# A change to a kernel

A Trainium2 kernel in raw Bass. Each change is traced through the code before it is run; then its result is given, and at the end why.

## The inputs

From the reference program:

~~~python
kernel_name = 'mk_hybrid_d1_jaxref_r8_0df43d'
~~~

The reference program's inputs, by name, type and shape:

~~~text
L0_attn_a_hidden_states: float32 [2, 2048, 128]
L0_attn_a_router_w: float32 [128, 4]
L0_attn_a_router_b: float32 [4]
L0_attn_a_ln_g: float32 [4, 128]
L0_attn_a_ln_b: float32 [4, 128]
L0_attn_a_m_win: float32 [128, 512]
L0_attn_a_m_conv: float32 [4, 256]
L0_attn_a_m_alog: float32 [256]
L0_attn_a_m_wbc: float32 [256, 128]
L0_attn_a_m_wdt: float32 [256]
L0_attn_a_m_dtb: float32 [256]
L0_attn_a_m_dskip: float32 [256]
L0_attn_a_m_wout: float32 [256, 128]
L0_attn_a_tc_theta: float32 []
L0_attn_a_tc_w: float32 [128, 128]
L0_attn_a_tc_b: float32 [128]
L0_attn_a_w_q: float32 [128, 128]
L0_attn_a_w_k: float32 [128, 128]
L0_attn_a_w_v: float32 [128, 128]
L0_attn_a_w_o: float32 [128, 128]
L0_attn_a_wlam_conv: float32 [4, 128]
L0_attn_a_moe_wg: float32 [128, 8]
L0_attn_a_moe_w1: float32 [8, 128, 512]
L0_attn_a_moe_b1: float32 [8, 512]
L0_attn_a_moe_w2: float32 [8, 512, 128]
L0_attn_a_moe_b2: float32 [8, 128]
L0_attn_b_W_q: float32 [128, 128]
L0_attn_b_b_q: float32 [128]
L0_attn_b_W_k: float32 [128, 128]
L0_attn_b_b_k: float32 [128]
L0_attn_b_W_v: float32 [128, 128]
L0_attn_b_b_v: float32 [128]
L0_attn_b_W_o: float32 [128, 128]
L0_attn_b_b_o: float32 [128]
L0_ffn_Wq: float32 [128, 1024]
L0_ffn_bq: float32 [1024]
L0_ffn_Wk: float32 [128, 1024]
L0_ffn_bk: float32 [1024]
L0_ffn_Wv: float32 [128, 1024]
L0_ffn_bv: float32 [1024]
L0_ffn_Wr: float32 [128, 16]
L0_ffn_br: float32 [16]
L0_ffn_Wo: float32 [256, 128]
L0_ffn_bo: float32 [128]
~~~

## The kernel

This version passes the check below. Parts that the changes do not touch are left out, as marked.

~~~python
from contextlib import ExitStack
import numpy as np
import concourse.bass as bass
from concourse import mybir
from concourse.alu_op_type import AluOpType as ALU
F32, BF16, I32 = mybir.dt.float32, mybir.dt.bfloat16, mybir.dt.int32
ACT = mybir.ActivationFunctionType
X = mybir.AxisListType.X
P = 128
D = 128
BANK = 512
NEG_LOG = 7
# ... lines 13 to 15 left out
        self.sem, self.base, self.events = sem, base, list(events)
# ... lines 17 to 20 left out
    def up(self, *event):
        assert self.events[self.raised] == event, (self.events[self.raised], event)
        self.raised += 1
        return self.sem, 1
class Loads:
    def __init__(self, sem, name, totals):
        self.sem, self.name, self.totals = sem, name, totals
        self.count = totals.get(name, 0)
    def one(self):
        self.count += 16
        self.totals[self.name] = self.count
        return self.sem, 16
    def all(self):
        return self.sem, self.count
# ... lines 35 to 41 left out
    half = P // 2
# ... lines 43 to 60 left out
    before = (o < h).astype(np.float32).reshape(1, 256)
# ... lines 62 to 70 left out
def build(nc, a, out, shape, phases=("M", "C", "D", "E", "F", "E2")):
    NB, S, _ = shape
    NT = S // P
    R = NB * NT
    T, V, A, G, SP = nc.tensor, nc.vector, nc.scalar, nc.gpsimd, nc.sync
    ctx = ExitStack()
    with ctx:
# ... lines 78 to 82 left out
        def signal(name, events):
            events = [e if isinstance(e, tuple) else (e,) for e in events]
            base = totals.get(name, 0)
            totals[name] = base + len(events)
            return Signal(semaphore(name), base, events)
        def loads(name):
            return Loads(semaphore(name), name, totals)
        def sb(stack, name, shp, dt=F32):
            return stack.enter_context(nc.sbuf_tensor(name, shp, dt))
        counts = {"dve_step": 0, "act_step": 0, "pool_step": 0}
        def vstep(ins):
            ins.then_inc(semaphore("dve_step"), 1)
            counts["dve_step"] += 1
            V.wait_ge(semaphore("dve_step"), counts["dve_step"])
        def gstep(ins):
            ins.then_inc(semaphore("pool_step"), 1)
            counts["pool_step"] += 1
            G.wait_ge(semaphore("pool_step"), counts["pool_step"])
# ... lines 101 to 110 left out
        psum = ctx.enter_context(nc.psum_tensor("psum", [P, 8, BANK], F32))
        bank = lambda k: psum[:, k, :]
        two = lambda k: psum[:, k:k + 2, :].rearrange("p b n -> p (b n)")
        res = sb(ctx, "residual", [P, R, D])
        hid = sb(ctx, "hidden", [P, R, D])
        norm = sb(ctx, "normed", [P, NT, D])
        chans = sb(ctx, "normed_channels", [P, NB, PAD + S])
        ident = sb(ctx, "ident", [P, P])
        identb = sb(ctx, "ident_bf16", [P, P], BF16)
# ... lines 120 to 144 left out
        def dve_norm(ph, src, dst, b, eps, j=None):
# ... lines 146 to 199 left out
        xt = a["hidden_states"].rearrange("b (i p) d -> p (b i) d", p=P)
# ... lines 201 to 210 left out
        def phase_M():
            DI = a["m_conv"].shape[1]
# ... lines 213 to 215 left out
            W = P // NB
# ... lines 217 to 219 left out
            NG = S // BANK
# ... lines 221 to 223 left out
            with ExitStack() as st:
# ... lines 225 to 259 left out
                shift = sb(st, "m_ln_shift", [P, R])
# ... lines 261 to 268 left out
                cs = sb(st, "tc_cos_sin", [P, 2])
# ... lines 270 to 279 left out
                half = lambda b: slice(W * b, W * b + W)
                mix = psum[:, 4:8, :].rearrange("p b (l n) -> p (b l) n", l=2)
                token = lambda n: (n // 4 % NB) * NT + 4 * (n // (4 * NB)) + n % 4
                part = ((0, 4 * NB), (4 * NB, R))
# ... lines 284 to 292 left out
                spread = signal("router_mean_spread", bs)
# ... lines 294 to 302 left out
                exped = signal("m_dt_exp", qs)
# ... lines 304 to 313 left out
                paired = signal("pieces_made", ks)
# ... lines 315 to 480 left out
                def pe_mix(i):
# ... lines 482 to 488 left out
                    slot = lambda l, b: bank(4 + l // 2)[half(b), (l % 2) * DI:(l % 2 + 1) * DI]
# ... lines 490 to 805 left out
                def act_front(i, j):
                    s = i % 2
                    pair = bank(ring_bank("sum", i, j)).rearrange("p (l n) -> p l n", l=2)
# ... lines 809 to 827 left out
                def act_y(i):
# ... lines 829 to 831 left out
                    A.copy(yT[:, :, :, half(i % 2)], misc_bank("y", i)[:, 0:C2 * P].rearrange("p (c b t) -> p c b t", c=C2, b=NB)).then_inc(*yT_done.up(i))
# ... lines 833 to 836 left out
                def act():
                    act_std("H", h_rs, 0)
                    act_std("M", n_rs, 0)
                    A.wait_ge(*ld.all())
# ... lines 841 to 852 left out
                    for i in ks:
# ... lines 854 to 879 left out
                        if i == 3:
                            A.wait_ge(*angle(0))
                            A.activation(cs[:, 0:1], tau[:, :], ACT.Sin)
                            A.activation(cs[:, 1:2], th[:, :], ACT.Sin).then_inc(*sines.up(0))
# ... lines 884 to 919 left out
                def pool():
                    G.wait_ge(*ld.all())
# ... lines 922 to 936 left out
                    pool_t(NG - 1)
                    leave(G)
                sp()
                pe()
# ... lines 941 to 947 stand in the diff
            HB = NH // 4
            MR = NG * HD
            INV = 0.7071067811865476
            SC = 1.0 / float(np.sqrt(HD))
            with ExitStack() as st:
                wqkv = sb(st, "w_qkv", [P, 3 * D])
                wo = sb(st, "w_o", [P, D])
# ... lines 955 to 1025 stand in the diff
                ld = loads("phase_loads")
                bs = range(NB)
                at = lambda kind: [s[1:] for s in seq if s[0] == kind]
                pair = lambda k, n: [(*e, m) for e in at(k) for m in range(n)]
                scaled = signal("wl_pool_ready", range(1))
                summed = signal("wl_sums_made", bs)
# ... lines 1032 to 1045 stand in the diff
                second_pass = signal("wl_shifted", at("exp"))
                exped = signal("exp_done", at("exp"))
                quads = [(b, g, kt) for b, g in rounds_c for kt in range(CT)]
                valued = signal("valued", [(*q, j) for q in quads for j in range(2)])
                oc_done = signal("out_copied", rounds_c)
                o_turned = signal("out_turned", pair("norm", 2))
                o_done = signal("wl_o_done", pair("norm", 2))
                wo_made = signal("made", [(b, j) for b in bs for j in range(2)])
                wo_read = signal("wl_out_read", [(b, j) for b in bs for j in range(2)])
                conved = signal("out_done", bs)
                y_turned = signal("y_turned", [(b, g) for b in bs for g in range(4)])
# ... lines 1057 to 1063 stand in the diff
                        SP.dma_start(wqkv[:, j * D:(j + 1) * D], a[n]).then_inc(*ld.one())
                    SP.dma_start(wo[:, :], a["w_o"]).then_inc(*ld.one())
                    with nc.allow_non_contiguous_dma("4 taps, a gain and a bias for each channel"):
# ... lines 1067 to 1072 stand in the diff
                    if old is not None:
                        kind, u = old[0], old[1:]
                        if kind == "turn":
                            T.wait_ge(*ch_dve("C", u[0], 2 * u[1]))
                            T.wait_ge(*ch_act("C", u[0], 2 * u[1] + 1))
                        elif kind == "co":
                            T.wait_ge(*ch_dve("Co", u[0], 0))
# ... lines 1080 to 1094 stand in the diff
                    if j == 0:
                        T.wait_ge(*ln_out("C", b))
                    for n in range(2):
                        pe_turn_group("C", b, 2 * j + n, bk + n, norm)
                def pe_qkv(b, j):
                    bk = pe_slot("qkv", b, j)
                    if j == 0:
                        T.wait_ge(*ld.all())
                        T.wait_ge(*summed(b))
# ... lines 1104 to 1145 stand in the diff
                        T.wait_ge(*exped(b, g, kt, 3))
                        if kt == 0 and round_at[b, g]:
                            T.wait_ge(*oc_done(*rounds_c[round_at[b, g] - 1]))
                    for hh in range(4):
                        n = unit_at[b, g, kt, hh] % 8
                        last = T.matmul(bank(6 + j)[32 * hh:32 * hh + HD + 1, :], vp[b][:, kt, 4 * g + hh, :],
                                        prob[:, n, j * BANK:(j + 1) * BANK], start=(kt == 0), stop=(kt == CT - 1),
                                        skip_group_check=True, tile_position=(0, 32 * hh))
                    last.then_inc(*valued.up(b, g, kt, j))
# ... lines 1155 to 1162 left out
                def pe_co(b):
                    T.wait_ge(*o_done(b, HB - 1, 1))
# ... lines 1165 to 1167 left out
                def pe_wo(b):
# ... lines 1169 to 1171 left out
                    for j in range(2):
                        T.matmul(bank(bk + j), wo[:, :], oT[:, j * BANK:(j + 1) * BANK], start=True, stop=True).then_inc(*wo_made.up(b, j))
                def pe_yt(b, j):
                    T.wait_ge(*conved(b))
                    bk = pe_slot("yt", b, j)
# ... lines 1177 to 1181 left out
                def pe():
                    enter(T)
                    for kind, *u in seq:
                        if kind == "turn":
# ... lines 1186 to 1197 stand in the diff
                            for half in range(2):
                                pe_av(*u, CT - 1, half)
                        elif kind == "norm":
                            pe_norm(*u)
                        elif kind == "co":
                            pe_co(*u)
                        elif kind == "wo":
                            pe_wo(*u)
# ... lines 1206 to 1233 stand in the diff
                    e.wait_ge(*ch_act("C", b, 3))
# ... lines 1235 to 1250 stand in the diff
                def dve_shift(b, g):
# ... lines 1252 to 1262 stand in the diff
                    if round_at[b, g]:
                        V.wait_ge(*o_turned(*rounds_c[round_at[b, g] - 1], 1))
                    V.tensor_copy(oc[:, :], two(6)).then_inc(*oc_done.up(b, g))
                def dve_norm_c(b, g):
                    if b and g == 0:
                        V.wait_ge(*ch_turned("Co", b - 1, 1))
                    for q4 in range(2):
                        V.wait_ge(*o_turned(b, g, q4))
                        v4 = bank(slot("norm", b, g) + q4).rearrange("p (q h x) -> p q h x", q=4, h=4)
                        vstep(V.reciprocal(rr[:, 4 * q4:4 * q4 + 4, :], v4[:, :, :, HD]))
# ... lines 1273 to 1277 left out
                def dve_co(b):
                    if b + 1 < NB:
                        V.wait_ge(*projected(b + 1, CT - 1))
                    dve_channels("Co", b, 0, slot("co", b), oT[:, 0:BANK])
                def dve_wo(b):
# ... lines 1283 to 1286 left out
                    for j in range(2):
                        V.wait_ge(*wo_made(b, j))
                        dj = dT[b][:, j * BANK:(j + 1) * BANK]
                        V.tensor_tensor(yv[:, j * BANK:(j + 1) * BANK, 0], bank(slot("wo", b) + j), dj, ALU.add)
                        V.tensor_tensor(yv[:, j * BANK:(j + 1) * BANK, 1], bank(slot("wo", b) + j), dj, ALU.subtract).then_inc(*wo_read.up(b, j))
# ... lines 1292 to 1303 left out
                def dve_yt(b, j):
# ... lines 1305 to 1308 left out
                        last = V.scalar_tensor_tensor(h, bank(slot("yt", b, j) + n).rearrange("p (q n) -> p q n", q=4), mask[:, b, 2:3], h, ALU.mult, ALU.add)
                    last.then_inc(*y_added.up(b, j))
                def dve():
# ... lines 1312 to 1314 left out
                    for kind, *u in seq:
                        if kind == "ln":
                            next(lns[u[0]], None)
                            if u == [0, 4]:
                                V.wait_ge(*ld.all())
                                V.tensor_scalar(gain[:, :], gain[:, :], INV, None, ALU.mult).then_inc(*scaled.up(0))
                                vstep(V.tensor_scalar(cw[:, :], cw[:, :], INV, None, ALU.mult))
                        elif kind == "turn":
                            dve_channels_c(u[0], 2 * u[1], slot("turn", *u))
                        elif kind == "haar" and u[0] == 0:
# ... lines 1325 to 1338 stand in the diff
                            dve_fin(*u)
                        elif kind == "norm":
                            dve_norm_c(*u)
                        elif kind == "co":
                            dve_co(*u)
                        elif kind == "wo":
# ... lines 1345 to 1347 left out
                        elif kind == "yt":
                            dve_yt(*u)
                    leave(V)
                def act_turn(b, j):
# ... lines 1352 to 1354 left out
                    A.activation(chan(b, g), bank(slot("turn", b, j) + 1), ACT.Identity, bias=gain[:, 1:2], scale=gain[:, 0:1]).then_inc(*ch_act.up("C", b, g))
                def act_qkv(b, j):
                    for i in (2 * j, 2 * j + 1):
                        g, q = i // 4, i % 4
                        if b and q == 0:
                            A.wait_ge(*parted(b - 1, g, 2))
# ... lines 1361 to 1372 stand in the diff
                    if n >= 8 and n % 4 == 0:
                        A.wait_ge(*valued(*quads[n // 4 - 2], 1))
                    A.activation(prob[:, n % 8, :], two(slot("exp", *u)), ACT.Exp, scale=SC).then_inc(*exped.up(*u))
                def act():
                    enter(A)
                    for kind, *u in seq:
                        if kind == "std":
                            act_norm("C", *u)
                        elif kind == "turn":
# ... lines 1382 to 1393 stand in the diff
                            act_channels("Co", *u, 1, slot("co", *u) + 1, oT[:, BANK:2 * BANK])
# ... lines 1395 to 1402 stand in the diff
                    for kind, *u in seq:
                        if kind == "haar" and u[0]:
# ... lines 1405 to 1416 stand in the diff
                dve()
                act()
# ... lines 1419 to 1422 left out
        def front_E(tag):
            fr = fronts[tag] = Front()
            fr.stack = st = ExitStack()
            NHE, HDE, NA = 16, 64, 4
            NPAIR = NA // 2
# ... lines 1428 to 1431 left out
            wo = buf("wo", [P, NPAIR, D])
# ... lines 1433 to 1440 left out
            bv = buf("bv", [P, NB, NA, HDE])
# ... lines 1442 to 1458 left out
            def sp_first():
                SP.dma_start(wr[:, :], a["Wr"]).then_inc(*ld.one())
                SP.dma_start(br[:, :], a["br"].rearrange("(o n) -> o n", o=1)).then_inc(*ld.one())
                SP.dma_start(wo[:, :, :], a["Wo"].rearrange("(j p) d -> p j d", p=P)).then_inc(*ld.one())
# ... lines 1463 to 1465 left out
            def sp_heads(b):
                SP.wait_ge(*chosen(b))
                for j in range(NA):
# ... lines 1469 to 1480 left out
                    SP.dma_start(bv[:, b, j, :], wide(a["bv"][at].rearrange("(o n) -> o n", o=1), 0, P)).then_inc(*sel.one())
# ... lines 1482 to 1485 left out
            def pe_dist(b, bk):
                T.wait_ge(*pool_(b))
                if b == 0:
                    T.wait_ge(*ld.all())
                T.matmul(bank(bk)[0:1, 0:NHE], pooled[:, :], wr[:, :], start=True, stop=True).then_inc(*dist.up(b))
            def dve_choose(b, bank_of):
# ... lines 1492 to 1501 left out
                if b == 0:
                    V.wait_ge(*ld.all())
# ... lines 1504 to 1568 left out
        def phase_D():
# ... lines 1570 to 1576 left out
            exped = signal("logits_exp", range(NB))
            fr = front_E("E")
            with ExitStack() as st:
# ... lines 1580 to 1589 left out
                gall = sb(st, "moe_gates_on_all", [P, 2, E_, BANK])
# ... lines 1591 to 1594 left out
                hbuf = sb(st, "moe_h", [P, 2, FT, BANK])
                yT = sb(st, "moe_yT", [P, 2, BANK])
# ... lines 1597 to 1603 stand in the diff
                units = [(b, g, e) for b, g in groups for e in range(E_)]
                NU, NGR = len(units), len(groups)
# ... lines 1606 to 1653 left out
                def sp():
# ... lines 1655 to 1663 left out
                    for k, (b, g) in enumerate(groups):
                        if g == 0:
                            SP.wait_ge(*g_copied(b))
                            SP.dma_start(spill[b].rearrange("e (i p) -> (e i) p", p=P), grow[:, :]).then_inc(*spilled.one())
                            SP.wait_ge(*spilled.all())
                            SP.dma_start(g8[:, b, :], spill[b]).then_inc(*few.one())
                        if k >= 2:
                            SP.wait_ge(*scaled((k - 1) * E_ - 1, FT - 1))
                        for half in range(2):
# ... lines 1673 to 1679 stand in the diff
                def pe_route(b):
                    for _ in range(FIRST_CH):
                        yield
                    T.wait_ge(*ln_out("D", b))
                    for g in range(4):
                        pe_turn_group("D", b, g, pe_late("ch", b, g), norm)
# ... lines 1686 to 1689 left out
                    if b == 0:
                        T.wait_ge(*ld.all())
# ... lines 1692 to 1700 left out
                def pe_down(n):
# ... lines 1702 to 1704 left out
                    if e == 0:
                        if k >= 2:
                            T.wait_ge(*y_copied(k - 2))
                        if g == 0:
                            T.wait_ge(few.sem, 16 * (b + 1))
# ... lines 1710 to 1720 left out
                def pe():
# ... lines 1722 to 1725 left out
                    for n, (b, g, e) in enumerate(units):
# ... lines 1727 to 1729 left out
                        if n < E_:
                            T.wait_ge(*ldw[e].all())
# ... lines 1732 to 1750 left out
                def dve_route(b):
# ... lines 1752 to 1761 left out
                    if b == 0:
                        V.wait_ge(*ld.all())
# ... lines 1764 to 1777 left out
                    V.tensor_tensor(lg[:, :, :], lg[:, :, :], col(mx), ALU.subtract).then_inc(*shifted.up(b))
                    yield
                    yield
                    V.wait_ge(*exped(b))
# ... lines 1782 to 1793 left out
                    if b:
                        V.wait_ge(spilled.sem, 16 * b)
# ... lines 1796 to 1802 left out
                def dve_finish(k):
                    b, g = groups[k]
                    V.wait_ge(*y_turned(k))
                    h = hid[:, b * NT + 4 * g:b * NT + 4 * g + 4, :].rearrange("p q n -> p (q n)")
# ... lines 1807 to 1814 stand in the diff
                    enter(V)
                    for _ in dve_route(0):
# ... lines 1817 to 1834 left out
                def act_route(b):
# ... lines 1836 to 1847 left out
                    A.activation(lg[:, :, :], lg[:, :, :], ACT.Exp).then_inc(*exped.up(b))
                    yield
                def act():
# ... lines 1851 to 1853 left out
                    A.wait_ge(*ld.all())
# ... lines 1855 to 1872 left out
                def pool():
                    enter(G)
                    for n, (b, g, e) in enumerate(units):
                        k = n // E_
                        if e % (E_ // 2) == 0:
                            G.wait_ge(spread[k % 2][e // (E_ // 2)].sem, 16 * (k // 2 + 1))
# ... lines 1879 to 1888 left out
        def phase_E(tag):
            fr = fronts[tag]
            NHE, HDE, NA, NPAIR = fr.NHE, fr.HDE, fr.NA, fr.NPAIR
            SC = 1.0 / float(np.sqrt(HDE))
            NPIECE, NQK = 12, 8
            with ExitStack() as st:
# ... lines 1895 to 1907 left out
                NP_ = len(fr.duos)
                units = [(n, i, h) for n in range(NP_) for i in range(NT) for h in range(2)]
                NU = len(units)
# ... lines 1911 to 1914 left out
                qk = [(n, m) for n in range(NP_) for m in range(NQK)]
# ... lines 1916 to 1922 left out
                maxed = signal("max_done", range(NU))
                exped = signal("exp_done", [(u, f) for u in range(NU) for f in range(2)])
                turned = signal("ffn_p_turned", [(u, g) for u in range(NU) for g in range(2)])
# ... lines 1926 to 1971 left out
                def sp_swap(n):
# ... lines 1973 to 1976 left out
                    for m in range(NQK):
                        kind, g, _ = qk_pieces[m]
                        if kind == "q":
                            SP.wait_ge(*qk_done(n, m))
                            cs = slice(g * BANK, (g + 1) * BANK)
# ... lines 1982 to 2014 left out
                def pe_scores(u):
# ... lines 2016 to 2021 left out
                    for f in range(2):
                        if u:
                            T.wait_ge(*exped(u - 1, f))
                        for jj in range(2):
                            half = slice(64 * jj, 64 * jj + 64)
                            last = T.matmul(bank(2 * f + jj), (q if jj == h else q_sw)[half, w, qs], k2[half, w, h, f, :], start=True, stop=True)
                        last.then_inc(*scored.up(u, f))
                def pe_turn(u, g):
# ... lines 2030 to 2035 left out
                    for q in range(8):
                        kt = 8 * g + q
                        for r in range(2):
                            half = slice(64 * r, 64 * r + 64)
# ... lines 2040 to 2256 left out
        def phase_F():
            HID = a["W_q"].shape[1]
            NH, HD = 16, HID // 16
            TERMS = [(i, j) for i in range(3) for j in range(3) if i + j < 4]
            ROWS = len(TERMS) * HD
            of_q = [slice(3 * i, min(3 * i + 3, 8)) for i in range(3)]
            of_k = [slice(j, 8, 3) for j in range(3)]
            STEPS = 2 * NH
            fr = front_E("E2")
            with ExitStack() as st:
                w = sb(st, "d_w", [P, 3 * HID])
                bias = sb(st, "d_b", [P, 3, HID])
                wo = sb(st, "d_wo", [P, HID])
                bo = sb(st, "d_bo", [P, HID])
                qkv = sb(st, "d_qkv", [P, 3, 3 * HID])
                rest = sb(st, "d_rest", [P, 2 * HID])
                part = sb(st, "d_parts", [P, 3, 2 * HID], BF16)
                uq = sb(st, "d_q_rows", [P, 2, NH // 2, 2, len(TERMS), HD], BF16)
                uk = sb(st, "d_k_rows", [P, 2, NH, 2, len(TERMS), HD], BF16)
                qT = sb(st, "d_qT", [2 * ROWS, 2, NH * P // 2], BF16)
                kT = sb(st, "d_kT", [2 * ROWS, 2, NH * P], BF16)
# ... lines 2278 to 2294 left out
                q_turned, k_turned = loads("diag_q_turned"), loads("diag_k_turned")
                q_before, k_before = q_turned.count, k_turned.count
                q_rows = lambda t: (q_turned.sem, q_before + 16 * (t + 1))
                k_rows = lambda t: (k_turned.sem, k_before + 16 * (t + 1))
                scored = signal("scored", range(R * STEPS))
                maxed = signal("max_done", range(R * STEPS))
# ... lines 2301 to 2353 left out
                def sp_rows(t):
                    s = t % 2
                    for spread, rows, done, u, dst in ((q_spread, q_rows, q_turned, uq, qT), (k_spread, k_rows, k_turned, uk, kT)):
                        SP.wait_ge(*spread(t))
                        if t >= 2:
                            SP.wait_ge(*scored((t - 1) * STEPS - 1))
                        if t:
                            SP.wait_ge(*q_rows(t - 1))
                            SP.wait_ge(*k_rows(t - 1))
                        if done is k_turned:
                            SP.wait_ge(*q_rows(t))
                        SP.dma_start_transpose(dst[:, s, :].rearrange("p (h n) -> p h n", n=P),
                                               u[:, s].rearrange("p h r n x -> p (h r n x)")).then_inc(*done.one())
# ... lines 2367 to 2388 left out
                def pe_score(t, n):
# ... lines 2390 to 2393 left out
                    for jj in range(2):
                        half = slice(ROWS * jj, ROWS * jj + ROWS)
# ... lines 2396 to 2469 left out
                    V.tensor_copy(oT[:, :], bank(side_bank("turn", t))[:, 0:P]).then_inc(*o_copied.up(t))
# ... lines 2471 to 2534 left out
                def pool_prep(t):
# ... lines 2536 to 2545 left out
                    for g in range(3):
                        for r in range(2):
                            rows = uq[:, s, :, r, of_q[g], :]
# ... lines 2549 to 2551 left out
                    for g in range(3):
                        for r in range(2):
                            rows = uk[:, s, :, r, of_k[g], :]
# ... lines 2555 to 2633 left out
~~~

## The check

Each version is built for the chip and then run in the instruction-level simulator with its race detector on. The run must end, and the outputs must be finite and agree with the reference within bounds. A version can fail by a data race, a semaphore race, a deadlock, NaN or inf, wrong values, a read of memory that it has not written, or a refusal by the build. The simulator fills memory that was never written with NaN and refuses most reads of bytes that still belong to an earlier tile. The race detector takes semaphore waits and drains, with what follows from them, as order. Queue order serves between TensorE's matmuls and transposes, except in the row-tile case below; on another engine it does not order a compute instruction's write after an earlier compute instruction's read, whatever the distance. It also counts as data races, when nothing orders them, two engines on one PSUM bank and 32-partition quadrant, reads included; two matmuls from different row tiles of one tiling mode into one bank and quadrant; and two Pool instructions in which different Q7 cores both read or both write the same 16 partitions, the cores being counted from each operand's start partition. A wait on an engine's compute instruction covers its earlier compute instructions. Most reads of SBUF or PSUM bytes last written under another tensor's name are refused, padding included.

## Change 1, to the kernel above

~~~diff
--- before.py
+++ after.py
@@ -941,7 +941,7 @@
                 dve()
                 act()
                 pool()
-        NG, HD, NH, ROWS, PITCH = 9, 8, 16, 75, 76
+        NG, HD, NH, ROWS = 9, 8, 16, 75
         def phase_C():
             B2 = S // 2
             CT = B2 // P
@@ -955,71 +955,62 @@
                 cw = sb(st, "wlam_conv", [P, 4])
                 gain = sb(st, "wl_gain", [P, 2])
                 aT = sb(st, "wl_sum", [P, B2])
-                dT0 = sb(st, "wl_diff", [P, B2])
+                dT = [sb(st, f"wl_diff_{b}", [P, B2]) for b in range(NB)]
                 qf = sb(st, "wl_q", [P, 2, 4, 2 * D])
-                part = sb(st, "wl_parts", [P, 2, 3, 4, 2 * D], BF16)
-                uq = sb(st, "wl_q_rows", [P, CT, NH, PITCH], BF16)
-                uk = sb(st, "wl_k_rows", [P, CT, NH, PITCH], BF16)
-                qT = sb(st, "wl_qT", [ROWS, 8, B2], BF16)
-                kT = sb(st, "wl_kT", [ROWS, 8, B2], BF16)
-                vp0 = sb(st, "wl_v", [P, CT, NH, HD + 1])
+                part = sb(st, "wl_parts", [P, 3, CT, 2 * D], BF16)
+                uq = sb(st, "wl_q_rows", [P, 2, 4, CT, P], BF16)
+                uk = sb(st, "wl_k_rows", [P, 4, CT, P], BF16)
+                qT = sb(st, "wl_qT", [P, 8, B2], BF16)
+                kT = sb(st, "wl_kT", [P, 8, B2], BF16)
+                vp = [sb(st, f"wl_v_{b}", [P, CT, NH, HD + 1]) for b in range(NB)]
                 negm = sb(st, "wl_negmax", [P, CT, NH])
                 mrest = sb(st, "wl_negmax_rest", [P, CT, 4])
                 prob = sb(st, "wl_p", [P, 8, 2 * BANK])
                 oc = sb(st, "wl_oT", [P, 2 * BANK])
                 rr = sb(st, "wl_recip", [P, CT, 4])
                 otok = sb(st, "wl_o", [P, CT, D])
-                spare = res[:, :, :].rearrange("p r n -> p (r n)")
-                dT = [dT0[:, :], spare[:, 0:B2]]
-                vp = [vp0[:, :, :, :], spare[:, B2:B2 + CT * NH * (HD + 1)].rearrange("p (t h x) -> p t h x", t=CT, h=NH)]
                 oT = aT
                 cv = norm[:, :, :].rearrange("p i n -> p (i n)")
                 seq = []
                 front = lambda b: {
                     "ln": [("ln", b, k) for k in range(5)] + [("std", b)] + [("ln", b, k) for k in range(5, 10)],
                     "qkv": [("turn", b, 0), ("turn", b, 1), ("haar", b)] + [("qkv", b, j) for j in range(CT // 2)],
-                    "part": [("part", b, g) for g in range(2)],
-                    "k": [("spread", b, "k", g) for g in range(2)],
-                    "q": [("spread", b, "q", g) for g in range(2)]}
-                def maxes(b, g):
-                    items = []
-                    for h in range(4 * g, 4 * g + 4):
-                        for i in range(CT):
-                            items.append(([("rows", b, h)] if h == 4 * g and i == 0 else [("rows", b, h + 1)] if i == 1 and h % 4 < 3 else []) + [("max", b, h, i)])
-                    return items
+                    "part": [("part", b, g) for g in range(2)]}
+                maxes = lambda b, g: [("max", b, h, i) for h in range(4 * g, 4 * g + 4) for i in range(CT)]
+                rounds_c = [(b, g) for b in range(NB) for g in range(HB)]
                 f0, f1 = front(0), front(1)
-                seq += f0["ln"] + f0["qkv"]
-                for g in range(2):
-                    seq += [f0["part"][g], f0["k"][g], f0["q"][g]]
-                for item in maxes(0, 0):
-                    seq += item
+                seq += f0["ln"] + f0["qkv"] + f0["part"] + [("spread", 0, 0), ("rows", 0, 0), ("spread", 0, 1)]
+                seq += maxes(0, 0) + [("shift", 0, 0)]
                 tail = [("co", 0), ("wo", 0)] + [("conv", 0, c) for c in range(4)] + [("yt", 0, 0), ("yt", 0, 1)]
                 extra = {(0, 0): {2 + 2 * k: [s] for k, s in enumerate(f1["ln"])},
                          (0, 1): {2: [f1["qkv"][0]], 8: [f1["qkv"][1]], 11: [f1["qkv"][2]],
                                   20: [f1["qkv"][3]], 22: [f1["qkv"][4]], 24: [f1["qkv"][5]], 26: [f1["qkv"][6]]},
-                         (0, 2): {0: [f1["part"][0]], 8: [f1["part"][1]], 24: [f1["k"][0]], 26: [f1["k"][1]]},
-                         (0, 3): {0: [f1["q"][0]], 1: [f1["q"][1]]},
+                         (0, 2): {0: [f1["part"][0]], 1: [f1["part"][1]]},
                          (1, 0): {10: tail[0:1], 14: tail[1:2], 17: tail[2:3], 20: tail[3:4], 23: tail[4:5], 26: tail[5:6], 30: tail[6:7], 31: tail[7:8]}}
-                rounds_c = [(b, g) for b in range(NB) for g in range(HB)]
                 for n, (b, g) in enumerate(rounds_c):
-                    seq.append(("shift", b, g))
                     if n:
                         seq.append(("fin", *rounds_c[n - 1]))
-                    seq += [("qrow", b, h) for h in range(4 * g, 4 * g + 4)]
-                    ahead = maxes(*rounds_c[n + 1]) if n + 1 < len(rounds_c) else []
-                    first_ahead = 9 if (b, g) == (0, HB - 1) else 0
+                    ahead = []
+                    if n + 1 < len(rounds_c):
+                        seq.append(("rows", *rounds_c[n + 1]))
+                        ahead = maxes(*rounds_c[n + 1])
                     for u in range(4 * CT):
-                        if u >= first_ahead and ahead:
-                            seq += ahead.pop(0)
                         seq.append(("exp", b, g, u // 4, u % 4))
+                        for _ in range((1 + (u % 3 == 2)) if u >= 3 else 0):
+                            if ahead:
+                                seq.append(ahead.pop(0))
+                                if not ahead:
+                                    seq.append(("shift", *rounds_c[n + 1]))
+                        if u == 2 and n + 2 < len(rounds_c) and (b, g) != (0, 2):
+                            seq.append(("spread", *rounds_c[n + 2]))
                         if u == 5 and n:
                             seq.append(("norm", *rounds_c[n - 1]))
                         seq += extra.get((b, g), {}).get(u, [])
-                    for item in ahead:
-                        seq += item
+                        if u == 2 and (b, g) == (0, 2):
+                            seq.append(("spread", *rounds_c[n + 2]))
                 seq += [("fin", *rounds_c[-1]), ("norm", *rounds_c[-1])]
                 seq += [("co", 1), ("wo", 1)] + [("conv", 1, c) for c in range(4)] + [("yt", 1, 0), ("yt", 1, 1)]
-                paired = [s for s in seq if s[0] in ("turn", "qkv", "rows", "max", "qrow", "exp", "norm", "co", "wo", "yt")]
+                paired = [s for s in seq if s[0] in ("turn", "qkv", "max", "exp", "norm", "co", "wo", "yt")]
                 slot_of = {s: n % 3 for n, s in enumerate(paired)}
                 before = {s: paired[n - 3] if n >= 3 else None for n, s in enumerate(paired)}
                 slot = lambda *step: 2 * slot_of[step]
@@ -1032,14 +1023,15 @@
                 projected = signal("projected", [(b, i) for b in bs for i in range(CT)])
                 copied = signal("wl_qkv_copied", [(b, i) for b in bs for i in range(CT)])
                 parted = signal("wl_part_made", pair("part", 3))
-                spread_v = signal("wl_spread_dve", at("spread"))
-                spread_a = signal("wl_spread_act", at("spread"))
-                spread_g = signal("wl_spread_pool", [s for s in at("spread") if s[1] == "q"])
-                rows_turned = signal("rows_turned", pair("rows", 2))
-                rows_q = signal("rows_by_act", at("rows"))
-                rows_k = signal("rows_by_dve", at("rows"))
-                q_turned = signal("wl_q_turned", at("qrow"))
-                q_done = [signal("wl_q_done_" + e, [u for u in at("qrow") if u[1] % 2 == n]) for n, e in enumerate(("act", "dve"))]
+                spread_q = signal("wl_q_spread", at("spread"))
+                spread_k = signal("wl_k_spread", at("spread"))
+                q_turned, k_turned = ([loads(f"wl_{w}_turned_{n}") for n in range(4)] for w in "qk")
+                q_before, k_before = ([x.count for x in xs] for xs in (q_turned, k_turned))
+                round_at = {r: n for n, r in enumerate(rounds_c)}
+                def q_rows(b, h, again):
+                    return q_turned[h % 4].sem, q_before[h % 4] + 16 * (2 * round_at[b, h // 4] + 1 + again)
+                def k_rows(b, h):
+                    return k_turned[h % 4].sem, k_before[h % 4] + 16 * (round_at[b, h // 4] + 1)
                 first_pass = signal("scored", at("max"))
                 maxed = signal("max_done", at("max"))
                 max_rows = signal("wl_max_rows", rounds_c)
@@ -1057,7 +1049,21 @@
                 y_added = signal("out_added", [(b, j) for b in bs for j in range(2)])
                 units = at("exp")
                 unit_at = {u: n for n, u in enumerate(units)}
-                round_at = {r: n for n, r in enumerate(rounds_c)}
+                in_lanes = lambda t, h: t[:, h % 8, :].rearrange("p (t n) -> p t n", n=P)
+                in_blocks = lambda u: u.rearrange("p t c -> p (t c)")
+                def sp_rows(b, g):
+                    n = round_at[b, g]
+                    SP.wait_ge(*spread_q(b, g))
+                    SP.wait_ge(*spread_k(b, g))
+                    if n >= 2:
+                        SP.wait_ge(*second_pass(*rounds_c[n - 2], CT - 1, 3))
+                    for hh in range(4):
+                        SP.dma_start_transpose(in_lanes(qT, 4 * g + hh), in_blocks(uq[:, n % 2, hh])).then_inc(*q_turned[hh].one())
+                        SP.dma_start_transpose(in_lanes(kT, 4 * g + hh), in_blocks(uk[:, hh])).then_inc(*k_turned[hh].one())
+                def sp_shifted(b, g):
+                    SP.wait_ge(*max_rows(b, g))
+                    for hh in range(4):
+                        SP.dma_start_transpose(in_lanes(qT, 4 * g + hh), in_blocks(uq[:, round_at[b, g] % 2, hh])).then_inc(*q_turned[hh].one())
                 def sp():
                     enter(SP)
                     for j, n in enumerate(("w_q", "w_k", "w_v")):
@@ -1067,6 +1073,11 @@
                         SP.dma_start(cw[:, :], a["wlam_conv"].rearrange("k d -> d k")).then_inc(*ld.one())
                         for n, t in enumerate(("ln_g", "ln_b")):
                             SP.dma_start(gain[:, n:n + 1], a[t][2, :].rearrange("(p o) -> p o", o=1)).then_inc(*ld.one())
+                    for kind, *u in seq:
+                        if kind == "rows":
+                            sp_rows(*u)
+                        elif kind == "shift":
+                            sp_shifted(*u)
                     leave(SP)
                 def pe_slot(*step):
                     old = before[step]
@@ -1080,15 +1091,12 @@
                             T.wait_ge(*ch_act("Co", u[0], 1))
                         elif kind == "qkv":
                             T.wait_ge(*copied(u[0], 2 * u[1] + 1))
-                        elif kind == "rows":
-                            T.wait_ge(*rows_q(*u))
-                            T.wait_ge(*rows_k(*u))
                         elif kind == "norm":
                             T.wait_ge(*o_done(*u, 1))
                         elif kind == "wo":
                             T.wait_ge(*wo_read(*u, 1))
                         else:
-                            T.wait_ge(*{"qrow": q_done[u[-1] % 2], "max": maxed, "exp": exped, "yt": y_added}[kind](*u))
+                            T.wait_ge(*{"max": maxed, "exp": exped, "yt": y_added}[kind](*u))
                     return 2 * slot_of[step]
                 def pe_turn(b, j):
                     bk = pe_slot("turn", b, j)
@@ -1104,42 +1112,24 @@
                     for i in (2 * j, 2 * j + 1):
                         T.matmul(bank(bk + i % 2)[:, 0:3 * D], aT[:, i * P:(i + 1) * P], wqkv[:, :],
                                  start=True, stop=True).then_inc(*projected.up(b, i))
-                def pe_rows(b, h):
-                    if h == 0:
-                        for spread in (spread_v, spread_a, spread_g):
-                            T.wait_ge(*spread(b, "q", 1))
-                    bk = pe_slot("rows", b, h)
-                    for n, u in enumerate((uq, uk)):
-                        bv = psum[0:ROWS, bk + n, :].bitcast(BF16)
-                        for q in range(CT):
-                            last = T.transpose(bv[:, q * P:(q + 1) * P], u[:, q, h, 0:ROWS], identb[:, :])
-                        last.then_inc(*rows_turned.up(b, h, n))
                 def pe_max(b, h, i):
                     if i == 0:
-                        T.wait_ge(*rows_q(b, h))
-                        T.wait_ge(*rows_k(b, h))
+                        T.wait_ge(*q_rows(b, h, 0))
+                        T.wait_ge(*k_rows(b, h))
                     bk = pe_slot("max", b, h, i)
                     for j in range(2):
-                        last = T.matmul(bank(bk + j), qT[:, h % 8, i * P:(i + 1) * P], kT[:, h % 8, j * BANK:(j + 1) * BANK],
+                        last = T.matmul(bank(bk + j), qT[0:ROWS, h % 8, i * P:(i + 1) * P], kT[0:ROWS, h % 8, j * BANK:(j + 1) * BANK],
                                         start=True, stop=True)
                     last.then_inc(*first_pass.up(b, h, i))
-                def pe_qrow(b, h):
-                    if h % 4 == 0:
-                        T.wait_ge(*max_rows(b, h // 4))
-                    bk = pe_slot("qrow", b, h)
-                    bv = psum[0:ROWS, bk, :].bitcast(BF16)
-                    for q in range(CT):
-                        last = T.transpose(bv[:, q * P:(q + 1) * P], uq[:, q, h, 0:ROWS], identb[:, :])
-                    last.then_inc(*q_turned.up(b, h))
                 def pe_exp(b, g, kt, hh):
                     if kt == 0:
-                        T.wait_ge(*q_done[hh % 2](b, 4 * g + hh))
+                        T.wait_ge(*q_rows(b, 4 * g + hh, 1))
                     if kt and hh in (2, 3):
                         pe_av(b, g, kt - 1, hh - 2)
                     bk = pe_slot("exp", b, g, kt, hh)
                     h = (4 * g + hh) % 8
                     for j in range(2):
-                        last = T.matmul(bank(bk + j), kT[:, h, kt * P:(kt + 1) * P], qT[:, h, j * BANK:(j + 1) * BANK], start=True, stop=True)
+                        last = T.matmul(bank(bk + j), kT[0:ROWS, h, kt * P:(kt + 1) * P], qT[0:ROWS, h, j * BANK:(j + 1) * BANK], start=True, stop=True)
                     last.then_inc(*second_pass.up(b, g, kt, hh))
                 def pe_av(b, g, kt, j):
                     if j == 0:
@@ -1186,12 +1176,8 @@
                             pe_turn(*u)
                         elif kind == "qkv":
                             pe_qkv(*u)
-                        elif kind == "rows":
-                            pe_rows(*u)
                         elif kind == "max":
                             pe_max(*u)
-                        elif kind == "qrow":
-                            pe_qrow(*u)
                         elif kind == "exp":
                             pe_exp(*u)
                         elif kind == "fin":
@@ -1206,28 +1192,35 @@
                         elif kind == "yt":
                             pe_yt(*u)
                     leave(T)
-                def spread_out(w, ts, n, c):
-                    u = (uq if w == "q" else uk)[:, ts, :, 0:MR].rearrange("p t h (i j x) -> p t h i j x", i=3, j=3)
-                    return u[:, :, :, n, c, :] if w == "q" else u[:, :, :, c, n, :]
-                part8 = lambda g, n, w: part[:, g, n, :, D * (w == "k"):D * (w == "k") + D].rearrange("p t (h x) -> p t h x", x=HD)
-                def spread(e, b, w, g, cs):
-                    if b:
-                        e.wait_ge(*(q_turned(b - 1, NH - 1) if w == "q" else rows_turned(b - 1, NH - 1, 1)))
-                    for n in range(3):
-                        e.wait_ge(*parted(b, g, n))
-                        for c in cs:
-                            last = (A.copy if e is A else e.tensor_copy)(spread_out(w, slice(4 * g, 4 * g + 4), n, c), part8(g, n, w))
+                def spread(e, step, w, b, g):
+                    n = round_at[b, g]
+                    for half in range(2):
+                        e.wait_ge(*parted(b, half, 2))
+                    if w == "q" and n >= 2:
+                        for hh in range(4):
+                            e.wait_ge(*q_rows(*rounds_c[n - 2][:1], 4 * rounds_c[n - 2][1] + hh, 1))
+                        step(e.memset(uq[:, n % 2, :, :, MR:MR + 3], 0.0))
+                    if w == "k" and n:
+                        for hh in range(4):
+                            e.wait_ge(*k_rows(*rounds_c[n - 1][:1], 4 * rounds_c[n - 1][1] + hh))
+                    u = (uq[:, n % 2] if w == "q" else uk[:, :, :, :])[:, :, :, 0:MR].rearrange("p h t (i j x) -> p h t i j x", i=3, j=3)
+                    for i in range(3):
+                        cs = slice(D * (w == "k") + 4 * HD * g, D * (w == "k") + 4 * HD * (g + 1))
+                        src = part[:, i, :, cs].rearrange("p t (h x) -> p h t x", x=HD)
+                        for j in range(3):
+                            last = e.tensor_copy(u[:, :, :, i, j, :] if w == "q" else u[:, :, :, j, i, :], src)
                     return last
                 def make_parts(e, step, b, g):
                     e.wait_ge(*copied(b, 4 * g + 3))
                     if b:
-                        for spread_ in (spread_v, spread_a, spread_g):
-                            e.wait_ge(*spread_(b - 1, "q", g))
+                        e.wait_ge(*spread_q(b - 1, HB - 1))
+                        e.wait_ge(*spread_k(b - 1, HB - 1))
+                    ts = slice(4 * g, 4 * g + 4)
                     for n in range(3):
                         if n:
                             e.wait_ge(*parted(b, g, n - 1))
-                            step(e.tensor_tensor(qf[:, g], qf[:, g], part[:, g, n - 1], ALU.subtract))
-                        e.tensor_copy(part[:, g, n], qf[:, g]).then_inc(*parted.up(b, g, n))
+                            step(e.tensor_tensor(qf[:, g], qf[:, g], part[:, n - 1, ts], ALU.subtract))
+                        e.tensor_copy(part[:, n, ts], qf[:, g]).then_inc(*parted.up(b, g, n))
                 def haar(e, b):
                     eo = chans[:, b, PAD:PAD + S].rearrange("p (t e) -> p t e", e=2)
                     e.wait_ge(*ch_dve("C", b, 2))
@@ -1235,16 +1228,10 @@
                     if b:
                         e.wait_ge(*projected(b - 1, CT - 1))
                     e.tensor_tensor(aT[:, :], eo[:, :, 0], eo[:, :, 1], ALU.add).then_inc(*summed.up(b))
-                    e.tensor_tensor(dT[b], eo[:, :, 0], eo[:, :, 1], ALU.subtract)
+                    e.tensor_tensor(dT[b][:, :], eo[:, :, 0], eo[:, :, 1], ALU.subtract)
                 def dve_channels_c(b, g, bk):
                     V.wait_ge(*ch_turned("C", b, g))
                     V.tensor_scalar(chan(b, g), bank(bk), gain[:, 0:1], gain[:, 1:2], ALU.mult, ALU.add).then_inc(*ch_dve.up("C", b, g))
-                def dve_rows(b, h):
-                    V.wait_ge(*rows_turned(b, h, 1))
-                    V.tensor_copy(kT[:, h % 8, :], psum[0:ROWS, slot("rows", b, h) + 1, :].bitcast(BF16)).then_inc(*rows_k.up(b, h))
-                def dve_qrow(b, h):
-                    V.wait_ge(*q_turned(b, h))
-                    V.tensor_copy(qT[:, h % 8, :], psum[0:ROWS, slot("qrow", b, h), :].bitcast(BF16)).then_inc(*q_done[1].up(b, h))
                 def dve_max(b, h, i):
                     V.wait_ge(*first_pass(b, h, i))
                     V.tensor_reduce(negm[:, i, h:h + 1], two(slot("max", b, h, i)), X, ALU.max, negate=True).then_inc(*maxed.up(b, h, i))
@@ -1252,11 +1239,14 @@
                     hs = slice(4 * g, 4 * g + 4)
                     V.wait_ge(*maxed(b, 4 * g + 3, CT - 1))
                     vstep(V.tensor_copy(mrest[:, :, :], negm[:, :, hs]))
+                    for hh in range(4):
+                        V.wait_ge(*q_rows(b, 4 * g + hh, 0))
+                    places = uq[:, round_at[b, g] % 2].rearrange("p h t c -> p t h c")
                     for n in range(3):
-                        last = V.tensor_copy(uq[:, :, hs, MR + n], mrest[:, :, :])
+                        last = V.tensor_copy(places[:, :, :, MR + n], mrest[:, :, :])
                         if n < 2:
                             vstep(last)
-                            vstep(V.tensor_tensor(mrest[:, :, :], mrest[:, :, :], uq[:, :, hs, MR + n], ALU.subtract))
+                            vstep(V.tensor_tensor(mrest[:, :, :], mrest[:, :, :], places[:, :, :, MR + n], ALU.subtract))
                     last.then_inc(*max_rows.up(b, g))
                 def dve_fin(b, g):
                     V.wait_ge(*valued(b, g, CT - 1, 1))
@@ -1325,14 +1315,10 @@
                             haar(V, 0)
                         elif kind == "part" and u[0] == 0:
                             make_parts(V, vstep, *u)
-                        elif kind == "spread":
-                            spread(V, *u, (0, 2) if u[1] == "k" else (0,)).then_inc(*spread_v.up(*u))
+                        elif kind == "spread" and u == [0, 0]:
+                            spread(V, vstep, "q", *u).then_inc(*spread_q.up(*u))
                         elif kind == "max":
                             dve_max(*u)
-                        elif kind == "rows":
-                            dve_rows(*u)
-                        elif kind == "qrow" and u[1] % 2:
-                            dve_qrow(*u)
                         elif kind == "shift":
                             dve_shift(*u)
                         elif kind == "fin":
@@ -1361,12 +1347,6 @@
                         A.wait_ge(*projected(b, i))
                         A.copy(qf[:, g, q, :], bank(slot("qkv", b, j) + i % 2)[:, 0:2 * D])
                         A.copy(vp[b][:, i, :, 0:HD], bank(slot("qkv", b, j) + i % 2)[:, 2 * D:3 * D].rearrange("p (h x) -> p h x", x=HD)).then_inc(*copied.up(b, i))
-                def act_rows(b, h):
-                    A.wait_ge(*rows_turned(b, h, 0))
-                    A.copy(qT[:, h % 8, :], psum[0:ROWS, slot("rows", b, h), :].bitcast(BF16)).then_inc(*rows_q.up(b, h))
-                def act_qrow(b, h):
-                    A.wait_ge(*q_turned(b, h))
-                    A.copy(qT[:, h % 8, :], psum[0:ROWS, slot("qrow", b, h), :].bitcast(BF16)).then_inc(*q_done[0].up(b, h))
                 def act_exp(*u):
                     A.wait_ge(*second_pass(*u))
                     n = unit_at[u]
@@ -1382,12 +1362,6 @@
                             act_turn(*u)
                         elif kind == "qkv":
                             act_qkv(*u)
-                        elif kind == "spread":
-                            spread(A, *u, (1,)).then_inc(*spread_a.up(*u))
-                        elif kind == "rows":
-                            act_rows(*u)
-                        elif kind == "qrow" and u[1] % 2 == 0:
-                            act_qrow(*u)
                         elif kind == "exp":
                             act_exp(*u)
                         elif kind == "co":
@@ -1395,8 +1369,8 @@
                     leave(A)
                 def pool():
                     enter(G)
-                    G.memset(uq[:, :, :, MR:PITCH], 0.0)
-                    gstep(G.memset(uk[:, :, :, MR:PITCH], 0.0))
+                    G.memset(uq[:, :, :, :, MR:P], 0.0)
+                    gstep(G.memset(uk[:, :, :, MR:P], 0.0))
                     for v in vp:
                         G.memset(v[:, :, :, HD:HD + 1], 1.0)
                     gstep(G.memset(uk[:, :, :, MR:MR + 3], 1.0))
@@ -1405,12 +1379,12 @@
                             haar(G, u[0])
                         elif kind == "part" and u[0]:
                             make_parts(G, gstep, *u)
-                        elif kind == "spread" and u[1] == "q":
-                            b, _, g = u
-                            if b and g == 0:
-                                G.wait_ge(*q_turned(b - 1, NH - 1))
-                                G.memset(uq[:, :, :, MR:MR + 3], 0.0)
-                            spread(G, *u, (2,)).then_inc(*spread_g.up(*u))
+                        elif kind == "spread":
+                            spread(G, gstep, "k", *u).then_inc(*spread_k.up(*u))
+                            if u == [0, 0]:
+                                G.wait_ge(*spread_q(0, 0))
+                            else:
+                                spread(G, gstep, "q", *u).then_inc(*spread_q.up(*u))
                     leave(G)
                 sp()
                 pe()
@@ -1597,7 +1571,6 @@
                 spill = nc.dram_tensor("moe_gate_spill", (NB, E_, S), F32).ap()
                 ld, ldw = loads("phase_loads"), [loads(f"moe_expert_loads_{e}") for e in range(E_)]
                 spilled = loads("moe_gates_spilled")
-                again = loads("token_loads")
                 few = loads("moe_gates_8_loads")
                 spread = [[loads(f"moe_gates_spread_{k}_{h}") for h in range(2)] for k in range(2)]
                 groups = [(b, g) for b in range(NB) for g in range(NG4)]
@@ -1673,7 +1646,6 @@
                             es = slice(half * E_ // 2, (half + 1) * E_ // 2)
                             SP.dma_start(gall[:, k % 2, es], wide(spill[b:b + 1, es, g * BANK:(g + 1) * BANK], 0, P)).then_inc(*spread[k % 2][half].one())
                         if k == 1:
-                            SP.dma_start(res[:, :, :], xt).then_inc(*again.one())
                             fr.sp_first()
                     fr.sp_heads(0)
                     leave(SP)
@@ -1807,8 +1779,6 @@
                     V.tensor_tensor(h, h, bank(late_bank("fin", k)), ALU.add).then_inc(*added.up(k))
                     if g == NG4 - 1:
                         V.wait_ge(*added(k))
-                        if b == 0:
-                            V.wait_ge(*again.all())
                         x = res[:, b * NT:(b + 1) * NT, :]
                         vstep(V.tensor_tensor(x, x, hid[:, b * NT:(b + 1) * NT, :], ALU.add))
                 def dve():
~~~

### Trace

1. The diff, hunk by hunk.
 - `PITCH` goes.
 - Two `dT` and two `vp` buffers replace views of `res`. `part` becomes [P,3,CT,256], `uq` [P,2,4,CT,P], `uk` [P,4,CT,P], and `qT`/`kT` get 128 partitions.
 - `seq` is rebuilt: rounds of four heads with steps spread, rows, max, shift, exp. The `qrow` step and the rows/qrow PSUM slots go.
 - Semaphores: `spread_q`, `spread_k`, and four each of `q_turned[hh]`/`k_turned[hh]`, read through `q_rows` and `k_rows`.
 - SP gains `sp_rows` and `sp_shifted` (DMA transposes). PE loses its rows and `qrow` transposes, and max/exp slice 0:ROWS.
 - Spreads move to Pool, except q of (0,0) on DVE. `make_parts`, `haar` and `dve_shift` are re-indexed.
 - ACT and DVE lose the row copies. Pool memsets take the new shapes.
 - Phase D loses the `res` reload and its wait.

2. Space, taking S=2048: B2=1024, CT=8. Bytes per partition: `uq` 19456→16384 and `uk` 19456→8192, so −14336. `part` stays at 12288. `dT` adds 4096 and `vp` adds 8*16*9*4=4608. The net is −5632, so the phase shrinks.

3. Is every byte of `uq`/`uk` written before a transpose reads all 128 columns? MR=72. Pool does `G.memset(uq[:, :, :, :, MR:P], 0.0)` and `uk[..., MR:P]`, then sets ones at 72:75. The spreads fill 0:72. `sp_rows` waits `spread_k(b, g)`, a Pool increment that follows the memsets, and `spread_q(b, g)`. Both halves of `uq` are covered.

4. Reuse of `uq[:, n % 2]`: round 2 overwrites round 0's half. `spread` waits `q_rows(..., 1)` of round n−2 for all four heads, then memsets 72:75 under `step`. `uk` waits `k_rows` of round n−1. The shift's write to 72..74 comes after `V.wait_ge(*q_rows(b, 4 * g + hh, 0))`. These buffers are guarded if the counts mean what they claim, which step 8 tests.

5. Reuse of `qT` lanes h%8: round 2 takes round 0's lanes 0..3. `sp_rows` waits `second_pass(*rounds_c[n - 2], CT - 1, 3)`, the last exp matmul, which covers earlier PE reads. The shifted rewrite waits `max_rows`; DVE reaches that after `maxed(b, 4g+3, 7)`, hence after the last `first_pass`. No matmul still reads the lane.

6. Shapes and operands: `in_lanes` gives [128, 8, 128] from `in_blocks` [128, 1024], bf16, issued from SP into SBUF. The Trainium skill restricts the DMA transpose to HWDGE, 2-byte data, an SBUF destination and partitions in multiples of 16, all met. All transposes in this phase go through SP, so there are not two transposing streams here. Spread copies have p,h,t,x on both sides: (128,4,8,8).

7. Can the queues lock? SP order: rows0, shift0, rows1, shift1, and so on.
 - rows1 needs spread(0,1), issued on Pool before the round loop and waiting only on parts and `k_rows` of round 0.
 - In loop n, Pool's spread(n+2) waits round n's shifted q and round n+1's k. SP issues rows n+1 after spread(n+1) and the exps of round n−1, so both are upstream.
 - (1,0) is spread at (0,2), u=2, after both parts at u=0 and 1. The parts wait `spread_q(0,3)`, queued in loop 1.
 - The 32 maxes start at u=3 with four per three exps, so they and the shift end near u=26, inside the loop. No cycle appears.

8. Counts on `q_turned[hh]`: two DMAs per round, each +16. Targets: rows0 → 16, shift0 → 32, rows1 → 48, shift1 → 64. Question: when rows1 is issued, is shift0 known to be complete?
 - `sp_shifted(0,0)` waits `max_rows(0,0)` and issues four DMAs with no later completion wait. The next SP step is `("rows", 0, 1)`, at the head of loop n=0.
 - Its waits are `spread_q(0,1)` and `spread_k(0,1)`; `if n >= 2` is false for n=1. spread(0,1) on Pool needs parts and `k_rows(0,0..3)`, all earlier than shift0. Nothing names q count 32.
 - So shift0 and rows1 are both in flight on `q_turned[0]`, and likewise on 1, 2 and 3.

9. What PE then waits for: `T.wait_ge(*q_rows(b, 4 * g + hh, 1))` is a wait for ≥32. From 16, shift0 adds up to 16 in parts, one per engine, and rows1 adds another 16 in parts. A value of 32 can be made of, say, 10 increments of shift0 and 6 of rows1. The Trainium skill says that two in-flight DMAs sharing a semaphore let such a wait pass before the first has landed, and that completion is not FIFO per issuing engine. Being on one SP queue therefore does not close it.

10. Does a later round close itself? For rows n+1 with n≥1, SP also waits `second_pass` of round n−1's last exp. That is independent of shift n, whose DMAs sit in loop n−1 after the last max. Middle trip: shift2 targets 96 and rows3 targets 112. The waits are spread(0,3), needing `q_rows` of round 1, and the exps of round 1. Neither includes count 96, so the same opening repeats up to rows7 after shift6.

11. The opposite neighbours, shift n after rows n: `sp_shifted` waits `max_rows`, raised by DVE after `q_rows(..., 0)` on all four heads. That pair is serial. For k, rows1 follows `spread_k(0,1)`, which waited `k_rows` of round 0, so k is serial as well. Only the shift→rows q pair is open.

12. `spread_q` has increments from both DVE (round 0) and Pool. Pool does `G.wait_ge(*spread_q(0, 0))` before its own first q increment, so that semaphore stays ordered.

13. Phase D: phase C no longer writes `res`, so the removed reload had only that overwrite to undo as far as printed lines show. Whether phase M alters `res` stands in left-out lines.

14. Weighing: buffers, shapes, space and queue order close. The open fault is the wait for 32 on each `q_turned[hh]`, which increments of two unordered DMAs can meet. It first arises in loop 0 with waits likely already met, so it does not need a rare schedule. Stale `qT` data or a data race would be its consequences, but the ambiguous semaphore wait comes first. The remaining doubt is whether the detector takes same-queue DMA increments as ordered. The forecast is a semaphore race.

Verdict before the run: it fails with a semaphore race (chance of passing: 29 in 100).

### Result

The version failed with a semaphore race.

~~~text
SemaphoreRace: SP (I-5313) increments semaphore 178:wl_q_turned_0 from 32 to 48 and is not ordered after PE (I-5564)'s wait for it >= 32, which can be met by SP (I-5307) (incremented it to 32) and also by this update: on hardware the wait may pass after either.
~~~

## Trying a fix

Steps 8 and 9 found it: I-5307 is shift0's transpose raising wl_q_turned_0 to 32, I-5313 is rows1's raising it to 48, and I-5564 is PE's wait for 32 through q_rows with again set. sp_rows must wait for every preceding shifted transpose; step 10's later rounds need this too.

~~~diff
--- before.py
+++ after.py
@@ -1058,4 +1058,8 @@
                     if n >= 2:
                         SP.wait_ge(*second_pass(*rounds_c[n - 2], CT - 1, 3))
+                    if n:
+                        pb, pg = rounds_c[n - 1]
+                        for hh in range(4):
+                            SP.wait_ge(*q_rows(pb, 4 * pg + hh, 1))
                     for hh in range(4):
                         SP.dma_start_transpose(in_lanes(qT, 4 * g + hh), in_blocks(uq[:, n % 2, hh])).then_inc(*q_turned[hh].one())
~~~

Each increment from 32 to 48, and its later counterparts, now follows the increments that completed the previous shift, so a wait for 32 has only one meaning for PE and Pool. The new wait names DMAs already issued on SP, adds no count and closes no cycle. Buffer reuse and the k counts recount as ordered. The remaining risk is a fault in left-out lines or in the rebuilt sequence that the first message hid. Chance of passing: 83 in 100.

The patched version passed the check.

The run confirms that waiting for the previous round's shifted transposes closes the race; it was not run on a chip. The patch cures the fault and gives up the overlap of those transposes with the next round's rows, the k transposes included, whose counts were already serial. The cause's "`sp_rows` must wait" is too strong: separate semaphores for the shifted transposes, suitably ordered among themselves, would also do. The run did not test that.

## Why change 1 failed

The wait is safe only if an increment that it does not count comes after the wait, or after the increments that it does count. The message rests on this, and the Trainium skill agrees: two in-flight DMAs on one semaphore can satisfy a wait before the first has landed, with stale reads measured on trn2. So a chip can be harmed, with exp reading unshifted `qT`. Before the change, PE transposes and ACT or DVE copies raised single-step signals, each semaphore from one engine.

The trace in hindsight. The forecast was right. Steps 8 and 9 decided it, and step 10 carries it to the later rounds.

The doubt in step 14 is settled: the detector does not take the increments of two DMAs as ordered with each other because both were issued from SP. Nothing orders them across the DMA engines over which they may be spread. Step 13 rested on left-out lines.

To carry over. When several DMAs share one counting semaphore, check for each wait that a DMA on it which the wait does not count is issued only after the waiter has passed or after the DMAs that the wait counts have completed; program order on the SP queue gives neither.
